# Rescheduling a two-layer graph-attention kernel: round planning, per-engine issue order and the second layer's tile order

A Trainium2 kernel in raw Bass, reviewed for correctness before it was run.

## The reference

~~~python
import numpy as np
import jax
import jax.numpy as jnp
def _softmax(x, axis=-1):
    return jax.nn.softmax(x, axis=axis)
def _gelu(x):
    return jax.nn.gelu(x, approximate=True)
def _silu(x):
    return jax.nn.silu(x)
def _sigmoid(x):
    return jax.nn.sigmoid(x)
def _layernorm(x, axis=-1, eps=1e-05):
    m = jnp.mean(x, axis=axis, keepdims=True)
    v = jnp.var(x, axis=axis, keepdims=True)
    return (x - m) / jnp.sqrt(v + eps)
def _scatter_add(tgt, idx, src, axis=0):
    return tgt.at[idx].add(src)
def _segment_sum(src, seg, n):
    return jax.ops.segment_sum(src, seg, n)
kernel_name = 'mk_adj_preln_d2_adj_r2_81eb5b'
def setup_inputs(seed: int=0):
    np.random.seed(seed)
    _w = jnp.asarray
    def _rec_inputs():
        import jax
        import jax.numpy as jnp
        _gk = jax.random.key(seed)
        x = -0.0005207 + 1.001 * jax.random.normal(jax.random.fold_in(_gk, 1), (8192, 128), jnp.float32)
        _w = (1.0 + jnp.arange(8192, dtype=jnp.float32)) ** (-0.5)
        _w = _w / _w.mean()
        _pij = jnp.clip(0.000488281 * _w[:, None] * _w[None, :], 0.0, 1.0)
        _a = jax.random.uniform(jax.random.fold_in(_gk, 2), (8192, 8192)) < _pij
        adj = _a.astype(jnp.int32)
        return (x, adj)
    x, adj = _rec_inputs()
    def _L0_gnn_setup():
        import jax, jax.numpy as jnp
        import numpy as np
        N = 4096
        D_IN = 128
        D_OUT = 128
        NEG_INF = -9000000000000000.0
        key = jax.random.key(seed)
        k1, k2, k3, k4 = jax.random.split(key, 4)
        node_features = jax.random.normal(k1, (N, D_IN), dtype=jnp.float32)
        adjacency_matrix = jax.random.randint(k2, (N, N), 0, 2, dtype=jnp.int32)
        W = jax.random.normal(k3, (D_OUT, D_IN), dtype=jnp.float32) / np.sqrt(D_IN)
        b_W = jnp.zeros((D_OUT,), dtype=jnp.float32)
        a_vec = jax.random.normal(k4, (2 * D_OUT,), dtype=jnp.float32) / np.sqrt(2 * D_OUT)
        b_a = jnp.zeros((1,), dtype=jnp.float32)
        return {'node_features': node_features, 'adjacency_matrix': adjacency_matrix, 'W': W, 'b_W': b_W, 'a_vec': a_vec, 'b_a': b_a}
    _L0_gnn_all = _L0_gnn_setup()
    _L0_gnn_in = {k: v for k, v in _L0_gnn_all.items() if k in ('W', 'b_W', 'a_vec', 'b_a')}
    del _L0_gnn_all
    def _L1_gnn_setup():
        import jax, jax.numpy as jnp
        import numpy as np
        N, F_IN, F_OUT = (4096, 128, 128)
        ALPHA = 0.2
        NEG = -9000000000000000.0
        key = jax.random.key(seed)
        k1, k2, k3, k4, k5 = jax.random.split(key, 5)
        h = jax.random.normal(k1, (N, F_IN), dtype=jnp.float32)
        adj = jax.random.randint(k2, (N, N), 0, 2, dtype=jnp.int32)
        W_w = jax.random.normal(k3, (F_IN, F_OUT), dtype=jnp.float32) / np.sqrt(F_IN)
        W_b = jax.random.normal(k4, (F_OUT,), dtype=jnp.float32) * 0.01
        a = jax.random.normal(k5, (2 * F_OUT, 1), dtype=jnp.float32) / np.sqrt(2 * F_OUT)
        return {'h': h, 'adj': adj, 'W_w': W_w, 'W_b': W_b, 'a': a}
    _L1_gnn_all = _L1_gnn_setup()
    _L1_gnn_in = {k: v for k, v in _L1_gnn_all.items() if k in ('W_w', 'W_b', 'a')}
    del _L1_gnn_all
    return {'x': x, 'adj': adj, 'L0_gnn_W': _L0_gnn_in['W'], 'L0_gnn_b_W': _L0_gnn_in['b_W'], 'L0_gnn_a_vec': _L0_gnn_in['a_vec'], 'L0_gnn_b_a': _L0_gnn_in['b_a'], 'L1_gnn_W_w': _L1_gnn_in['W_w'], 'L1_gnn_W_b': _L1_gnn_in['W_b'], 'L1_gnn_a': _L1_gnn_in['a']}
def reference(x, adj, L0_gnn_W, L0_gnn_b_W, L0_gnn_a_vec, L0_gnn_b_a, L1_gnn_W_w, L1_gnn_W_b, L1_gnn_a):
    import jax
    import jax.numpy as jnp
    def _L0_gnn_ref(node_features, adjacency_matrix, W, b_W, a_vec, b_a):
        import jax, jax.numpy as jnp
        import numpy as np
        N = 4096
        D_IN = 128
        D_OUT = 128
        NEG_INF = -9000000000000000.0
        h = node_features @ W.T + b_W
        a1, a2 = (a_vec[:D_OUT], a_vec[D_OUT:])
        e = (h @ a1)[:, None] + (h @ a2)[None, :] + b_a[0]
        e = jnp.where(e > 0, e, 0.2 * e)
        scores = jnp.where(adjacency_matrix > 0, e, jnp.float32(NEG_INF))
        attention = jax.nn.softmax(scores, axis=1)
        h_prime = attention @ h
        return h_prime
    def _L1_gnn_ref(h, adj, W_w, W_b, a):
        import jax, jax.numpy as jnp
        import numpy as np
        N, F_IN, F_OUT = (4096, 128, 128)
        ALPHA = 0.2
        NEG = -9000000000000000.0
        Wh = h @ W_w + W_b
        a1 = a[:F_OUT, 0]
        a2 = a[F_OUT:, 0]
        e = jax.nn.leaky_relu((Wh @ a1)[:, None] + (Wh @ a2)[None, :], negative_slope=ALPHA)
        attention = jnp.where(adj > 0, e, NEG)
        attention = jax.nn.softmax(attention, axis=1)
        h_prime = attention @ Wh
        return h_prime
    h = jnp.maximum(_layernorm(x, axis=-1), 0.0)
    x = x + _L0_gnn_ref(h, adj, L0_gnn_W, L0_gnn_b_W, L0_gnn_a_vec, L0_gnn_b_a)
    h = jnp.maximum(_layernorm(x, axis=-1), 0.0)
    x = x + _L1_gnn_ref(h, adj, L1_gnn_W_w, L1_gnn_W_b, L1_gnn_a)
    return x
_drawn_inputs = setup_inputs
def setup_inputs(seed=0):
    import zlib
    import numpy as np
    out = dict(_drawn_inputs(seed))
    spreads = {'L0_gnn_b_W': (0.0, 0.1)}
    factors = {'L1_gnn_W_b': 6.954}
    for name, (base, spread) in spreads.items():
        noise = np.random.default_rng([zlib.crc32(name.encode()), seed]).standard_normal(out[name].shape)
        drawn = base * np.exp(spread * noise) if base else spread * noise
        out[name] = jnp.asarray(drawn.astype(out[name].dtype))
    for name, factor in factors.items():
        out[name] = (out[name] * factor).astype(out[name].dtype)
    return out
~~~

## The kernel before

This version passed the check below.

Parts that the change does not touch are left out, as marked.

~~~python
import concourse.bass as bass
from concourse import mybir
from contextlib import ExitStack
import math
NODES = 8192
DIM = 128
LAYERS = 2
EPS = 1e-5
TILE = 128
TILES = NODES // TILE
ONE, POS_T, NEG_S = DIM, DIM + 1, DIM + 2
EXT = DIM + 3
TABLE = DIM + 2
LEAK = 0.2
NO_EDGE = 9e15
MAX_T, MAX_S, MAX_W, MAX_B = 16.0, 32.0, 1.0, 128.0
LIMITS = [MAX_W, MAX_B, MAX_S, MAX_T]
PLANES = 8
WORDS = NODES // PLANES
BANK = 512
QUARTERS = 4
QCOLS = NODES // QUARTERS
HALVES = 2
HCOLS = NODES // HALVES
ADJ_SLOTS = 4
ROW_C, OFF_C, END_C, SEL_C = 0, 1, 2, 3
EDGES_PER_ROW = 4
MARGIN = 4.0
LIST_SLOTS = 4
WEIGHT_SLOTS = 8
EXT_SLOTS = 4
X_SLOTS = 3
X_GROUP = 4
X_GROUPS = TILES // X_GROUP
NODE_ROUNDS = 7
DENSE_NODES = 4
DENSE_STEPS = TILES // DENSE_NODES
MASK_STEPS = 16
class EdgeList:
    def __init__(self, ident, tile, part, parts, cap, groups, chunks, base):
        self.id, self.tile, self.part, self.parts = ident, tile, part, parts
        self.cap, self.groups, self.chunks, self.base = cap, groups, chunks, base
        self.order = None
        self.first = None
def plan_lists():
    lists, base = [], 0
    for t in range(1, TILES):
        parts = 2 if t < 4 else 1
        cap = 32 if t < 8 else 24 if t < 20 else 16
        groups = 16 if t < 8 else 8
        mean = EDGES_PER_ROW * NODES * (math.sqrt(t + 1) - math.sqrt(t)) / math.sqrt(TILES) / parts
        chunks = math.ceil((mean + MARGIN * math.sqrt(mean)) / TILE)
        for part in range(parts):
            lists.append(EdgeList(len(lists), t, part, parts, cap, groups, chunks, base))
            base += chunks
    return lists, base
LISTS, CHUNKS = plan_lists()
EDGE_SLOTS = 0
for _e in LISTS:
    _e.first, EDGE_SLOTS = EDGE_SLOTS, EDGE_SLOTS + _e.cap
OF_TILE = [[e for e in LISTS if e.tile == t] for t in range(TILES)]
MAX_CHUNKS = max(e.chunks for e in LISTS)
MAX_CAP = max(e.cap for e in LISTS)
MAX_PICKS = max(e.cap * e.chunks for e in LISTS)
class Unit:
    def __init__(self, tile, lists):
        self.tile, self.lists = tile, lists
def plan_rounds():
    heavy, light = list(range(12)), list(range(12, TILES))
    order = light[-10:]
    rest = light[:-10]
    for i in range(12):
        order += [heavy[i]] + rest[3 * i:3 * i + 3]
    order += rest[36:]
    extract, n = {}, 0
    for k, t in enumerate(order):
        extract[k + 1] = OF_TILE[t]
        for e in OF_TILE[t]:
            e.order, e.round = n, k + 1
            n += 1
    first_dense = order.index(0) + 2
    waiting = [Unit(t, OF_TILE[t]) for t in order if t]
    sums, k, budget = {first_dense + DENSE_STEPS - 1: [Unit(0, [])]}, NODE_ROUNDS + 1, 0
    while waiting:
        budget = min(budget + 7, 14)
        lists = 0
        while waiting and waiting[0].lists[-1].round + 1 < k and lists + len(waiting[0].lists) <= 2:
            u = waiting[0]
            size = sum(e.chunks for e in u.lists)
            if k < TILES and budget < size and lists:
                break
            if k < TILES and budget < min(size, 14):
                break
            budget -= size
            lists += len(u.lists)
            sums.setdefault(k, []).append(waiting.pop(0))
        k += 1
    in_order = [Unit(t, OF_TILE[t]) for t in range(1, TILES)]
    in_order.insert(3 * DENSE_STEPS + 2, Unit(0, []))
    return order, extract, in_order, sums, k, first_dense
ORDER, EXTRACT, UNITS, SUMS, ROUNDS, FIRST_DENSE = plan_rounds()
TURN_0 = ORDER.index(0)
SUM_ORDER = [[u for k in range(ROUNDS) for u in SUMS.get(k, [])], UNITS]
FIRST_UNIT = [0, len(UNITS)]
U_OF = [{id(u): n for n, u in enumerate(us)} for us in SUM_ORDER]
FINISHED = [[u.tile for u in us] for us in SUM_ORDER]
F_OF = [{t: n for n, t in enumerate(ts)} for ts in FINISHED]
G_OF = []
for _us in SUM_ORDER:
    _n = len(G_OF) * len(LISTS)
    G_OF.append({e.id: _n + i for i, e in enumerate(e for u in _us for e in u.lists)})
GATHERED, SUMMED, _done, _slots = [{}, {}], [{}, {}], 0, [0] * LIST_SLOTS
for _l, _us in enumerate(SUM_ORDER):
    for _u in _us:
        for _e in _u.lists:
            _done += _e.chunks
            _slots[G_OF[_l][_e.id] % LIST_SLOTS] += _e.chunks
            SUMMED[_l][_e.id] = _done
            GATHERED[_l][_e.id] = _slots[G_OF[_l][_e.id] % LIST_SLOTS]
IN_ORDER = [[e for u in us for e in u.lists] for us in SUM_ORDER]
BY_G = IN_ORDER[0] + IN_ORDER[1]
def packs(k, q):
    steps = MASK_STEPS // QUARTERS - 1
    return QUARTERS * k + q + 1 + (steps * QUARTERS if k > TURN_0 else steps * (q + 1) if k == TURN_0 else 0)
NODES_OF_ROUND = [list(range(TILES * k // NODE_ROUNDS, TILES * (k + 1) // NODE_ROUNDS)) for k in range(NODE_ROUNDS)]
def gat_kernel(nc, x, adj, w_0, b_w_0, a_vec_0, b_a_0, w_1, b_w_1, a_1, out):
    F32, F16, BF16, I8, I32, FP8 = (mybir.dt.float32, mybir.dt.float16, mybir.dt.bfloat16, mybir.dt.int8, mybir.dt.int32,
                                     mybir.dt.float8e4)
    ALU, ACT, AX = mybir.AluOpType, mybir.ActivationFunctionType, mybir.AxisListType
    ds = bass.ds
    table = [nc.dram_tensor(f"node_table_{l}", (NODES, TABLE), F32, kind="Internal").ap() for l in range(LAYERS)]
    st_dram = [nc.dram_tensor(f"t_and_neg_s_{l}", (2, NODES), F32, kind="Internal").ap() for l in range(LAYERS)]
    x1_dram = nc.dram_tensor("x_after_layer_0", (NODES, DIM), F32, kind="Internal").ap()
    with ExitStack() as ctx:
        def sb(name, shape, dt):
            return ctx.enter_context(nc.sbuf_tensor(name, shape, dt))
        def ps(name, cols=BANK):
            return ctx.enter_context(nc.psum_tensor(name, [128, cols], F32))
        def sem(name):
            return ctx.enter_context(nc.semaphore(name))
        adj_sb = sb("adj_sb", [128, ADJ_SLOTS, HCOLS], I32)
        sign_bytes, gathered_bytes = 2 * NODES, LIST_SLOTS * MAX_CHUNKS * TABLE * 4
        work = sb("work", [128, sign_bytes + gathered_bytes], FP8)
        sign = work[:, 0:sign_bytes].rearrange("p (s c) -> p s c", s=2)
        gathered = work[:, sign_bytes:sign_bytes + gathered_bytes].bitcast(F32).rearrange("p (s c d) -> p s c d", s=LIST_SLOTS, d=TABLE)
# ... lines 146 to 171 left out
        row_of = sb("row_of", [128, CHUNKS], F32)
        degree = sb("degree", [128, len(LISTS)], F32)
        tile_degree = sb("tile_degree", [128, 2, 1], F32)
        true_degree = sb("true_degree", [128, QUARTERS * TILES], F32)
        overfull = sb("overfull", [128, len(LISTS)], F32)
        z = sb("z", [128, LIST_SLOTS, MAX_CHUNKS], F32)
        leaky = sb("leaky", [128, LIST_SLOTS, MAX_CHUNKS], F32)
# ... lines 179 to 218 left out
        bias = [sb(f"bias_{l}", [128, EXT], F32) for l in range(LAYERS)]
        n_limits = len(LIMITS)
        n_flags = LAYERS * n_limits + 3
        largest = sb("largest", [128, LAYERS * n_limits], F32)
# ... lines 223 to 262 left out
        N_CONST = 25 + PLANES
        x_src = [x, x1_dram]
        x_dst = [x1_dram, out]
        def tiles_of(units):
            return [u.tile for u in units]
        def lists_of(units):
            return [e for u in units for e in u.lists]
        def finish_index(l, t):
# ... lines 271 to 329 left out
        def _(pool):
# ... lines 331 to 354 left out
                pool.iota(list_hi[:, p, ROW_C:ROW_C + 1], pattern=[[1, 1]], base=1, channel_multiplier=1,
                          allow_small_or_imprecise_dtypes=True).then_inc(constants, 1)
            for b in range(PLANES):
                pool.memset(bit_word[:, b:b + 1], WORDS << b).then_inc(constants, 1)
            pool.wait_ge(constants, 16 + PLANES)
            pool.tensor_scalar(word_part[:], count_h[:, 0:WORDS], 1.0 / WORDS, 1.0, ALU.mult, ALU.mult).then_inc(constants, 1)
            pool.tensor_scalar(ident_h[:, 0, :], ident[:], 1.0, 1.0, ALU.mult, ALU.mult).then_inc(constants, 1)
            pool.wait_ge(constants, 18 + PLANES)
            for b in range(1, PLANES):
                pool.tensor_scalar(ident_h[:, b, :], ident[:], float(1 << b), 1.0, ALU.mult, ALU.mult).then_inc(constants, 1)
            nat_v = nat[:].rearrange("p (c t) -> p c t", c=2)
            def power(m):
                pool.wait_ge(var_done, m + 1)
                if m >= 2:
                    pool.wait_ge(ext_done, m - 1)
                pool.tensor_tensor(rstd[:, m % 2, :], var_eps[:, m % 2, :], minus_half[:], ALU.pow).then_inc(rstd_done, 1)
            def node_sums(l, t):
                m = node_index(l, t)
                pool.wait_ge(ext_done, m + 1)
                if m % TILES == 0:
                    if l:
                        pool.wait_ge(mean_ready, 1)
                        pool.wait_ge(s_ready, 1)
                    pool.tensor_copy(h_sum[:], ext[:, m % EXT_SLOTS, 0:DIM]).then_inc(summed_h, 1)
                else:
                    pool.wait_ge(summed_h, m)
                    pool.tensor_tensor(h_sum[:], h_sum[:], ext[:, m % EXT_SLOTS, 0:DIM], ALU.add).then_inc(summed_h, 1)
                pool.tensor_copy(nat_v[:, :, t:t + 1], ext[:, m % EXT_SLOTS, POS_T:NEG_S + 1].rearrange("p (c o) -> p c o", o=1)) \
                    .then_inc(st_kept, 1)
            def gather(l, e):
                g = G_OF[l][e.id]
                pool.wait_ge(list_ready, e.order + 1)
                if g >= LIST_SLOTS:
                    pool.wait_ge(chunk_summed, SUMMED[(g - LIST_SLOTS) // len(LISTS)][BY_G[g - LIST_SLOTS].id])
                for c in range(e.chunks):
                    pool.indirect_dma_start(out=gathered[:, g % LIST_SLOTS, c, :], out_offset=None, in_=table[l],
                                            in_offset=bass.IndirectOffsetOnAxis(ap=source[:, e.base + c:e.base + c + 1], axis=0)) \
                        .then_inc(rows_gathered[g % LIST_SLOTS], 16)
            for k in range(ROUNDS + 1):
                if k < NODE_ROUNDS:
                    for m in NODES_OF_ROUND[k]:
                        power(m)
                        if m:
                            node_sums(0, m - 1)
                if k == NODE_ROUNDS:
                    node_sums(0, TILES - 1)
                    wait_table(pool, 0)
                for t in tiles_of(SUMS.get(k - 2, [])):
                    node_sums(1, t)
                for t in tiles_of(SUMS.get(k - 1, [])):
                    power(node_index(1, t))
                for e in lists_of(SUMS.get(k + 1, [])):
                    gather(0, e)
            for t in tiles_of(SUMS.get(ROUNDS - 1, [])):
                node_sums(1, t)
            wait_table(pool, 1)
            for e in IN_ORDER[1]:
                gather(1, e)
        @block.tensor
        def _(pe):
            pe.wait_ge(weights_loaded, 7 * 16)
            pe.wait_ge(constants, 7)
            for l in range(LAYERS):
                pe.transpose((ps_t if l else ps_s)[:, 0:128], w_raw[l][:], ident[:]).then_inc(setup_pe, 1)
            pe.wait_ge(setup_dve, LAYERS)
            w_oi = [w_raw[0], w_tr[1]]
            for l in range(LAYERS):
                pe.matmul(ps_h[:, 8 * l:8 * l + 3], w_oi[l][:], id_and_a[l][:, DIM:EXT], start=True, stop=True) \
                  .then_inc(setup_pe, 1)
                pe.matmul(acc[l][:, 0:EXT], b_wide[l], id_and_a[l], start=True, stop=True).then_inc(setup_pe, 1)
            pe.wait_ge(setup_dve, LAYERS + 1)
            pe.wait_ge(constants, N_CONST)
            def pack(k, q):
                pe.wait_ge(cast_done, QUARTERS * k + q + 1)
                if q == 0:
                    if k:
                        before_it = OF_TILE[ORDER[k - 1]]
                        if before_it:
                            pe.wait_ge(tops_done, before_it[-1].order + 1)
                        else:
                            pe.wait_ge(mask_kept, MASK_STEPS)
                    for h in range(2):
                        pe.matmul(packed[:, BANK * h:BANK * (h + 1)], ident_h[:, 0, :], word_part[:, BANK * h:BANK * (h + 1)],
                                  start=True, stop=False, skip_group_check=True)
                for b in range(PLANES // QUARTERS * q, PLANES // QUARTERS * (q + 1)):
                    for h in range(2):
                        first = WORDS * b + BANK * h
                        mm = pe.matmul(packed[:, BANK * h:BANK * (h + 1)], ident_h[:, b, :], sign[:, k % 2, first:first + BANK],
                                       start=False, stop=(b == PLANES - 1), skip_group_check=True)
                mm.then_inc(pack_done, 1)
            def turn_mask(q):
                pe.wait_ge(cast_done, QUARTERS * TURN_0 + q + 1)
                for j in range(MASK_STEPS // QUARTERS * q, MASK_STEPS // QUARTERS * (q + 1)):
                    if j == 0:
                        pe.wait_ge(tops_done, OF_TILE[ORDER[TURN_0 - 1]][-1].order + 1)
                    if j >= 2:
                        pe.wait_ge(mask_kept, j - 1)
                    for c in range(BANK // TILE):
                        first = BANK * j + TILE * c
                        mm = pe.matmul(packed[:, BANK * (j % 2) + TILE * c:BANK * (j % 2) + TILE * (c + 1)],
                                       sign[:, TURN_0 % 2, first:first + TILE], ident_h[:, 0, :], start=True, stop=True,
                                       skip_group_check=True)
                    mm.then_inc(pack_done, 1)
            def pack_or_turn(k, q):
                if k == TURN_0:
                    turn_mask(q)
# ... lines 461 to 467 left out
            def dense_sum(l, g):
# ... lines 469 to 474 left out
                for c in range(DENSE_NODES):
                    mm = pe.matmul(dense_acc[:, 0:DIM + 1], dense_w[:, TILE * c:TILE * (c + 1)], dense_h[:, n % 2, c, 0:DIM + 1],
                                   start=(g == 0 and c == 0), stop=False, skip_group_check=True)
                mm.then_inc(dense_summed, 1)
            def offsets(e):
# ... lines 480 to 495 left out
            def spread_s(l, units):
                lists = lists_of(units)
                if not lists:
                    return
# ... lines 500 to 517 left out
            def sum_unit(l, u):
# ... lines 519 to 527 left out
                for e in u.lists:
                    g = G_OF[l][e.id]
                    pe.wait_ge(rows_gathered[g % LIST_SLOTS], 16 * GATHERED[l][e.id])
                    for c in range(e.chunks):
                        w = SUMMED[l][e.id] - e.chunks + c
                        pe.wait_ge(weighted, w + 1)
                        pe.matmul(acc[n % 2][:, 0:DIM + 1], weights[:, w % WEIGHT_SLOTS, :], gathered[:, g % LIST_SLOTS, c, 0:DIM + 1],
                                  start=False, stop=(e is u.lists[-1] and c == e.chunks - 1), skip_group_check=True).then_inc(chunk_summed, 1)
            def turn(m):
                pe.wait_ge(centred_done, m + 1)
                if m >= TILES:
                    pe.wait_ge(mean_kept, 1)
                if m:
                    pe.wait_ge(copied, m)
                if m > TILES:
                    pe.wait_ge(ext_done, m)
                pe.transpose(ps_t[:, 0:DIM], centred[:, m % 2, :], ident[:]).then_inc(turned, 1)
            def project(m):
                pe.wait_ge(copied, m + 1)
                if m:
                    pe.wait_ge(ext_done, m)
                pe.matmul(dense_bank(m)[:, 0:EXT], centred_t[:, m % 2, :], w_ext[m // TILES][:], start=True, stop=True).then_inc(projected, 1)
            def close_nodes(l):
                pe.wait_ge(summed_h, TILES * (l + 1))
                pe.wait_ge(copied, TILES * (l + 1))
                pe.wait_ge(ext_done, TILES * (l + 1))
                pe.matmul(ps_t[:, 0:DIM], averager[:], h_sum[:], start=True, stop=True).then_inc(mean_ready, 1)
            for k in range(ROUNDS + 1):
                units, fresh = SUMS.get(k, []), [node_index(1, t) for t in tiles_of(SUMS.get(k - 1, []))]
                lists = EXTRACT.get(k, [])
                if k < NODE_ROUNDS:
                    if k == 0:
                        turn(0)
                    ms = NODES_OF_ROUND[k]
                    for q in range(QUARTERS):
                        for m in ms[len(ms) * q // QUARTERS:len(ms) * (q + 1) // QUARTERS]:
                            project(m)
                            if m + 1 < TILES:
                                turn(m + 1)
                        pack(k, q)
                    for e in lists:
                        offsets(e)
                        turn_list(e)
                    continue
                if k == NODE_ROUNDS:
                    close_nodes(0)
                    spread_s_row(0)
                pack_or_turn(k, 0)
                for e in lists[:1]:
                    if e.parts == 1:
                        offsets(e)
                pack_or_turn(k, 1)
                if fresh:
                    turn(fresh[0])
                pack_or_turn(k, 2)
                for e in lists[:1]:
                    if e.parts > 1:
                        offsets(e)
                    turn_list(e)
                if fresh:
                    project(fresh[0])
                pack_or_turn(k, 3)
                spread_s(0, SUMS.get(k + 1, []))
                if dense_step_of(k) is not None:
                    dense_sum(0, dense_step_of(k))
                for u in units:
                    sum_unit(0, u)
                for m in fresh[1:]:
                    turn(m)
                    project(m)
                for e in lists[1:]:
                    offsets(e)
                    turn_list(e)
            close_nodes(1)
            pe.wait_ge(broken_known, 1)
            pe.wait_ge(mean_kept, 2)
            pe.matmul(ps_t[:, 0:n_flags], averager[:], broken[:], start=True, stop=True).then_inc(broken_counted, 1)
            spread_s_row(1)
            spread_s(1, UNITS[:1])
            for i, u in enumerate(UNITS):
                spread_s(1, UNITS[i + 1:i + 2])
                sum_unit(1, u)
                if i % 3 == 2 and i // 3 < DENSE_STEPS:
                    dense_sum(1, i // 3)
        @block.scalar
        def _(act):
            def cast(k, q):
                n = HALVES * k + q // 2
                act.wait_ge(adj_loaded[n % ADJ_SLOTS], 16 * (n // ADJ_SLOTS + 1))
                if k >= 2:
                    act.wait_ge(pack_done, packs(k - 2, q))
                t, part = ORDER[k], q % 2
                nc.scalar.activation(sign[:, k % 2, QCOLS * q:QCOLS * (q + 1)], adj_sb[:, n % ADJ_SLOTS, QCOLS * part:QCOLS * (part + 1)],
                                     ACT.Relu, saturate=False, accum_out=true_degree[:, QUARTERS * t + q:QUARTERS * t + q + 1]).then_inc(cast_done, 1)
            def keep_mask(j):
                act.wait_ge(pack_done, packs(TURN_0 - 1, QUARTERS - 1) + j + 1)
                nc.scalar.activation(mask_t[:, BANK * j:BANK * (j + 1)], packed[:, BANK * (j % 2):BANK * (j % 2 + 1)], ACT.Sign,
                                     saturate=False, accum_out=mask_degree[:, j:j + 1]).then_inc(mask_kept, 1)
            def load_dense(l, g):
                n = DENSE_STEPS * l + g
                if g == 0:
                    wait_table(act, l)
                if n == 0:
                    act.wait_ge(centred_done, TILES)
                if n >= 2:
                    act.wait_ge(dense_summed, n - 1)
                rows = table[l].rearrange("(t p) d -> p t d", p=TILE)
                act.dma_start(dense_h[:, n % 2, :, :], rows[:, DENSE_NODES * g:DENSE_NODES * (g + 1), :]).then_inc(dense_loaded[n % 2], 16)
            def dense_prob(l, g):
# ... lines 637 to 652 left out
            def exp(l, e):
                g = G_OF[l][e.id]
                act.wait_ge(leaky_done, g + 1)
                if g >= LIST_SLOTS:
                    act.wait_ge(weighted, SUMMED[(g - LIST_SLOTS) // len(LISTS)][BY_G[g - LIST_SLOTS].id])
                nc.scalar.activation(prob[:, g % LIST_SLOTS, 0:e.chunks], leaky[:, g % LIST_SLOTS, 0:e.chunks], ACT.Exp).then_inc(prob_done, 1)
            def node_0(m):
                if m == 0:
                    copy_turned(0)
                if m + 1 < TILES:
                    copy_turned(m + 1)
                    if (m + 1) % X_GROUP == X_GROUP - 1 and (m + 1) // X_GROUP + X_SLOTS < X_GROUPS:
                        load_x((m + 1) // X_GROUP + X_SLOTS)
                if m:
                    store_table(act, 0, m - 1)
            def cast_ahead(k, q):
                if k + 1 < TILES:
                    cast(k + 1, q)
            for q in range(QUARTERS):
                cast(0, q)
            for k in range(ROUNDS + 1):
                units, fresh = SUMS.get(k, []), tiles_of(SUMS.get(k - 1, []))
                if k < NODE_ROUNDS:
                    ms = NODES_OF_ROUND[k]
                    for q in range(QUARTERS):
                        for m in ms[len(ms) * q // QUARTERS:len(ms) * (q + 1) // QUARTERS]:
                            node_0(m)
                        cast_ahead(k, q)
                    continue
                if k == NODE_ROUNDS:
                    store_table(act, 0, TILES - 1)
                if k == NODE_ROUNDS:
                    keep_s_row(0)
                def cast_or_keep(q):
                    cast_ahead(k, q)
                    if k == TURN_0:
                        for j in range(MASK_STEPS // QUARTERS * q, MASK_STEPS // QUARTERS * (q + 1)):
                            keep_mask(j)
                cast_or_keep(0)
                for e in lists_of(units):
                    exp(0, e)
                if dense_step_of(k) is not None:
                    dense_prob(0, dense_step_of(k))
                cast_or_keep(1)
                for t in fresh:
                    store_x_new(act, 0, t)
                for t in fresh[:1]:
                    copy_turned(node_index(1, t))
                cast_or_keep(2)
                for t in tiles_of(SUMS.get(k - 2, [])):
                    store_table(act, 1, t)
                for t in tiles_of(SUMS.get(k, [])):
                    load_x_old(act, 0, t)
                cast_or_keep(3)
                for t in fresh[1:]:
                    copy_turned(node_index(1, t))
                if dense_step_of(k + 1) is not None:
                    load_dense(0, dense_step_of(k + 1))
            for t in tiles_of(SUMS.get(ROUNDS - 1, [])):
                store_table(act, 1, t)
            keep_s_row(1)
            load_dense(1, 0)
            load_dense(1, 1)
            for i, u in enumerate(UNITS):
                for e in u.lists:
                    exp(1, e)
                if i % 3 == 2 and i // 3 < DENSE_STEPS:
                    dense_prob(1, i // 3)
                    if i // 3 + 2 < DENSE_STEPS:
                        load_dense(1, i // 3 + 2)
        @block.vector
        def _(dve):
            steps = [0]
            def step(ins):
                steps[0] += 1
                ins.then_inc(dve_steps, 1)
                return steps[0]
            def settle(n=None):
                dve.wait_ge(dve_steps, steps[0] if n is None else n)
            def node_stats(m):
                if m >= TILES:
                    dve.wait_ge(x_done, m - TILES + 1)
                else:
                    dve.wait_ge(x_loaded[(m // X_GROUP) % X_SLOTS], 16 * (m // X_GROUP // X_SLOTS + 1))
                if m >= 2:
                    dve.wait_ge(mean_done, m - 1)
                nc.vector.bn_stats(stats[:, m % 2, :], x_of(m)).then_inc(stats_done, 1)
            def node_mean(m):
                dve.wait_ge(stats_done, m + 1)
                if m >= 2:
                    dve.wait_ge(centred_done, m - 1)
                    dve.wait_ge(var_done, m - 1)
                nc.vector.bn_aggr(mean_var[:, m % 2, :], stats[:, m % 2, :]).then_inc(mean_done, 1)
            def node_centre(m):
                dve.wait_ge(mean_done, m + 1)
                if m >= 2:
                    dve.wait_ge(turned, m - 1)
                nc.vector.tensor_scalar(centred[:, m % 2, :], x_of(m), mean_var[:, m % 2, 0:1], 0.0, ALU.subtract, ALU.max) \
                    .then_inc(centred_done, 1)
# ... lines 752 to 911 left out
            def leak(l, e):
# ... lines 913 to 917 left out
                nc.vector.scalar_tensor_tensor(out=leaky[:, slot, 0:e.chunks], in0=z[:, slot, 0:e.chunks], scalar=LEAK,
                                               in1=z[:, slot, 0:e.chunks], op0=ALU.mult, op1=ALU.max).then_inc(leaky_done, 1)
            def mark_lone(l, u):
                n = finish_index(l, u.tile)
                ids = [e.id for e in OF_TILE[u.tile]]
                if ids:
                    dve.wait_ge(degree_known, OF_TILE[u.tile][-1].order + 1)
                    of_tile = degree[:, ids[0]:ids[0] + 1]
                else:
                    of_tile = degree_0[:, 0:1]
                if len(ids) > 1:
                    step(nc.vector.tensor_reduce(tile_degree[:, n % 2, :], degree[:, ids[0]:ids[-1] + 1], AX.X, ALU.add))
                    settle()
# ... lines 931 to 933 left out
                nc.vector.tensor_scalar(lone[:, n % 2, :], ident[:], of_tile, None, ALU.is_gt).then_inc(lone_done, 1)
            def weigh(l, e):
                g = G_OF[l][e.id]
                slot = g % LIST_SLOTS
# ... lines 938 to 988 left out
            def open_layer(l):
                dve.wait_ge(st_kept, TILES * (l + 1))
                t_all, neg_s = nat[:, 0:TILES], nat[:, TILES:2 * TILES]
                if l:
                    dve.wait_ge(s_spread, len(LISTS))
                    dve.wait_ge(dense_summed, DENSE_STEPS)
                nc.vector.tensor_scalar(dense_w[:, 0:TILE], ident[:], nat[:, TILES:TILES + 1], float(-NODES), ALU.mult, ALU.mult) \
# ... lines 996 to 1045 left out
            def choose_pending():
                while pending:
                    choose_sources(pending.pop())
            def rest_of(e):
# ... lines 1050 to 1054 left out
            for k in range(ROUNDS + 1):
                units, done = SUMS.get(k, []), SUMS.get(k - 1, [])
                lists, fresh = EXTRACT.get(k, []), [node_index(1, t) for t in tiles_of(done)]
                if k < NODE_ROUNDS:
                    for e in lists:
# ... lines 1060 to 1076 left out
                choose_pending()
                if lists_of(units):
                    dve.wait_ge(s_spread, G_OF[0][lists_of(units)[-1].id] + 1)
                for e in lists_of(units):
                    add_s_and_t(0, e)
                if k == TURN_0 + 1:
                    dve.wait_ge(cast_done, QUARTERS * (TURN_0 + 1))
                    step(nc.vector.tensor_reduce(degree_0[:, 0:1], true_degree[:, 0:QUARTERS], AX.X, ALU.add))
                for u in done:
                    invert(0, u)
                for e in lists_of(units):
                    leak(0, e)
                for u in done:
                    finish(0, u)
                dense_step = dense_step_of(k)
                if dense_step is not None:
                    dense_scores(0, dense_step)
                for e in head:
                    word_tops(e)
                for m in fresh:
                    node_stats(m)
                for e in head:
                    read_words(e)
                for m in fresh:
                    node_mean(m)
                for e in head:
                    read_word(e)
                for m in fresh:
                    node_centre(m)
                for e in head:
                    read_bits(e)
                    read_columns(e)
                    edge_keys(e)
                    edge_tops(e)
                    count_edges(e)
                if dense_step is not None:
                    dense_mask(0, dense_step)
                for u in units:
                    mark_lone(0, u)
                for e in head:
                    spread_rows(e)
                    pending.append(e)
                for e in lists_of(units):
                    weigh(0, e)
                for m in fresh:
                    node_ext(m)
                for e in lists[1:]:
                    rest_of(e)
            open_layer(1)
            mark_broken()
            choose_path()
            def scores(u):
                if u.lists:
                    dve.wait_ge(s_spread, G_OF[1][u.lists[-1].id] + 1)
                for e in u.lists:
                    add_s_and_t(1, e)
                for e in u.lists:
                    leak(1, e)
            scores(UNITS[0])
            for i, u in enumerate(UNITS):
                mark_lone(1, u)
                if i % 3 == 2 and i // 3 < DENSE_STEPS:
                    dense_scores(1, i // 3)
                if i + 1 < len(UNITS):
                    scores(UNITS[i + 1])
                for e in u.lists:
                    weigh(1, e)
                if i:
                    invert(1, UNITS[i - 1])
                    finish(1, UNITS[i - 1])
                if i % 3 == 2 and i // 3 < DENSE_STEPS:
                    dense_mask(1, i // 3)
            invert(1, UNITS[-1])
            finish(1, UNITS[-1])
        fast_path.close()
        h_all = member[:, 0:NODES * 4].bitcast(F32).rearrange("p (t d) -> p t d", d=DIM)
        score = adj_sb[:, 2:4, :].rearrange("p s c -> p (s c)").bitcast(F32)
        t_wide = work[:, 0:NODES * 4].bitcast(F32)
        adj_rows = adj_sb[:, 0:2, :].rearrange("p s c -> p (s c)")
        limit = adj_rows.bitcast(F32)
        row_max, row_sum, row_scale = tile_degree[:, 0, :], tile_degree[:, 1, :], rden[:, 0, :]
        scalar_of = nat[:, TILES:2 * TILES]
        class GeneralSems:
            def __init__(self, l):
                self.x_loaded, self.x_normal, self.scaled = sem(f"gx_loaded_{l}"), sem(f"gx_normal_{l}"), sem(f"gx_scaled_{l}")
                self.node_steps, self.turned, self.copied = sem(f"gnode_steps_{l}"), sem(f"gturned_{l}"), sem(f"gcopied_{l}")
                self.projected, self.node_done = sem(f"gprojected_{l}"), sem(f"gnode_done_{l}")
                self.nat_turned, self.nat_copied = sem(f"gnat_turned_{l}"), sem(f"gnat_copied_{l}")
                self.st_stored, self.t_loaded = sem(f"gst_stored_{l}"), sem(f"gt_loaded_{l}")
                self.rows_loaded, self.row_steps = sem(f"grows_loaded_{l}"), sem(f"grow_steps_{l}")
                self.shifted, self.exp_done = sem(f"gshifted_{l}"), sem(f"gexp_done_{l}")
                self.p_turned, self.p_copied, self.p_used = sem(f"gp_turned_{l}"), sem(f"gp_copied_{l}"), sem(f"gp_used_{l}")
                self.x_done, self.x_stored = sem(f"gx_done_{l}"), sem(f"gx_stored_{l}")
        G = [GeneralSems(l) for l in range(LAYERS)]
        general_block = ctx.enter_context(nc.Block())
        def in_order(eng, counter, base, steps):
            done = [0]
            def step(ins):
                done[0] += 1
                assert done[0] <= steps
                ins.then_inc(counter, 1)
                eng.wait_ge(counter, base + done[0])
                eng.nop(nofuse=True)
            return step
        @general_block.sync
        def _(sp):
            with sp.If(sp.value_load(use_general[0:1, 0:1]) > 0):
                for l in range(LAYERS):
                    g = G[l]
                    with sp.Fori(0, TILES) as t:
                        sp.dma_start(x_old[:, 0, :], x_src[l][ds(t * TILE, TILE), :]).then_inc(g.x_loaded, 16)
                        sp.wait_ge(g.node_done, t + 1)
                        sp.nop(nofuse=True)
                    sp.wait_ge(g.nat_copied, 1)
                    sp.dma_start(st_dram[l].rearrange("c (t m) -> (c t) m", m=TILE), nat_t[:]).then_inc(g.st_stored, 16)
                    sp.wait_ge(g.st_stored, 16)
                    sp.dma_start(t_wide, st_dram[l][0, :].partition_broadcast(128)).then_inc(g.t_loaded, 16)
                    with sp.Fori(0, TILES) as t:
# ... lines 1195 to 1261 left out
        def _(dve):
            node_steps, row_steps = 5, 7
            with dve.If(dve.value_load(use_general[0:1, 0:1]) > 0):
                for l in range(LAYERS):
                    g = G[l]
                    with dve.Fori(0, TILES) as t:
                        step = in_order(dve, g.node_steps, node_steps * t, node_steps)
                        dve.wait_ge(g.x_loaded, 16 * t + 16)
                        dve.nop(nofuse=True)
# ... lines 1271 to 1289 left out
                    with dve.Fori(0, TILES) as t:
                        step = in_order(dve, g.row_steps, row_steps * t, row_steps)
                        dve.wait_ge(g.rows_loaded, 32 * t + 32)
                        dve.nop(nofuse=True)
# ... lines 1294 to 1311 left out
_INS = ['x', 'adj', 'L0_gnn_W', 'L0_gnn_b_W', 'L0_gnn_a_vec', 'L0_gnn_b_a', 'L1_gnn_W_w', 'L1_gnn_W_b', 'L1_gnn_a']
def kernel(**inputs):
# ... lines 1314 to 1319 left out
    for name in _INS:
        a = _np.ascontiguousarray(inputs[name])
        arrays[f"in_{name}_dram"] = a
        args.append(nc.dram_tensor(f"in_{name}_dram", a.shape, _mybir.dt.from_np(a.dtype), kind="ExternalInput").ap())
    args.append(nc.dram_tensor("out_0_dram", (NODES, DIM), _mybir.dt.float32, kind="ExternalOutput").ap())
# ... lines 1325 to 1328 left out
~~~

## The change

The change aims to shorten stalls in the software pipeline without touching the arithmetic. The minimum lag between an edge list's extraction and its use grows by one round. Row gathers are issued ahead of the node bookkeeping on the Pool engine, old rows are loaded a round earlier, and the tensor engine finishes more adjacency packing before it turns fresh nodes and lists. Layer 1 visits tiles in the extraction order, and its vector loop is regrouped so that each unit's scores, the previous unit's finish and the unit's weights follow one another.

~~~diff
--- before.py
+++ after.py
@@ -83,9 +83,9 @@
     sums, k, budget = {first_dense + DENSE_STEPS - 1: [Unit(0, [])]}, NODE_ROUNDS + 1, 0
     while waiting:
         budget = min(budget + 7, 14)
         lists = 0
-        while waiting and waiting[0].lists[-1].round + 1 < k and lists + len(waiting[0].lists) <= 2:
+        while waiting and waiting[0].lists[-1].round + 2 < k and lists + len(waiting[0].lists) <= 2:
             u = waiting[0]
             size = sum(e.chunks for e in u.lists)
             if k < TILES and budget < size and lists:
                 break
@@ -94,9 +94,9 @@
             budget -= size
             lists += len(u.lists)
             sums.setdefault(k, []).append(waiting.pop(0))
         k += 1
-    in_order = [Unit(t, OF_TILE[t]) for t in range(1, TILES)]
+    in_order = [Unit(t, OF_TILE[t]) for t in order if t]
     in_order.insert(3 * DENSE_STEPS + 2, Unit(0, []))
     return order, extract, in_order, sums, k, first_dense
 ORDER, EXTRACT, UNITS, SUMS, ROUNDS, FIRST_DENSE = plan_rounds()
 TURN_0 = ORDER.index(0)
@@ -398,14 +398,14 @@
                             node_sums(0, m - 1)
                 if k == NODE_ROUNDS:
                     node_sums(0, TILES - 1)
                     wait_table(pool, 0)
+                for e in lists_of(SUMS.get(k + 1, [])):
+                    gather(0, e)
                 for t in tiles_of(SUMS.get(k - 2, [])):
                     node_sums(1, t)
                 for t in tiles_of(SUMS.get(k - 1, [])):
                     power(node_index(1, t))
-                for e in lists_of(SUMS.get(k + 1, [])):
-                    gather(0, e)
             for t in tiles_of(SUMS.get(ROUNDS - 1, [])):
                 node_sums(1, t)
             wait_table(pool, 1)
             for e in IN_ORDER[1]:
@@ -576,18 +576,18 @@
                 for e in lists[:1]:
                     if e.parts == 1:
                         offsets(e)
                 pack_or_turn(k, 1)
+                pack_or_turn(k, 2)
                 if fresh:
                     turn(fresh[0])
-                pack_or_turn(k, 2)
+                pack_or_turn(k, 3)
                 for e in lists[:1]:
                     if e.parts > 1:
                         offsets(e)
                     turn_list(e)
                 if fresh:
                     project(fresh[0])
-                pack_or_turn(k, 3)
                 spread_s(0, SUMS.get(k + 1, []))
                 if dense_step_of(k) is not None:
                     dense_sum(0, dense_step_of(k))
                 for u in units:
@@ -700,9 +700,9 @@
                     copy_turned(node_index(1, t))
                 cast_or_keep(2)
                 for t in tiles_of(SUMS.get(k - 2, [])):
                     store_table(act, 1, t)
-                for t in tiles_of(SUMS.get(k, [])):
+                for t in tiles_of(SUMS.get(k + 1, [])):
                     load_x_old(act, 0, t)
                 cast_or_keep(3)
                 for t in fresh[1:]:
                     copy_turned(node_index(1, t))
@@ -1131,20 +1131,18 @@
                 for e in u.lists:
                     add_s_and_t(1, e)
                 for e in u.lists:
                     leak(1, e)
-            scores(UNITS[0])
             for i, u in enumerate(UNITS):
-                mark_lone(1, u)
+                scores(u)
                 if i % 3 == 2 and i // 3 < DENSE_STEPS:
                     dense_scores(1, i // 3)
-                if i + 1 < len(UNITS):
-                    scores(UNITS[i + 1])
-                for e in u.lists:
-                    weigh(1, e)
                 if i:
                     invert(1, UNITS[i - 1])
                     finish(1, UNITS[i - 1])
+                mark_lone(1, u)
+                for e in u.lists:
+                    weigh(1, e)
                 if i % 3 == 2 and i // 3 < DENSE_STEPS:
                     dense_mask(1, i // 3)
             invert(1, UNITS[-1])
             finish(1, UNITS[-1])
~~~

## The check

The check is the build for the chip, then a run in the instruction-level simulator with its race detector on. The run must end, and the outputs must be finite and agree with the reference within bounds. The ways it can end:

A. it passes
B. a data race: two accesses to the same memory (SBUF, PSUM or DRAM) that nothing orders, a PSUM bank conflict among them
C. a semaphore race: a wait that different increments can meet, or an increment or clear that is not ordered with a wait and can change what the wait sees
D. deadlock or hang: instructions wait on each other for ever, whether the build finds the cycle, the simulator stops, or the run times out
E. NaN or inf turns up in an output or on the way
F. wrong values: finite, but they differ from the reference by more than the check allows
G. a read of memory that was never written or still holds another tile's data, or an access out of bounds
H. the build refuses the kernel: no space, an operand or instruction that the hardware rules do not allow, or a check of the builder such as low-precision accumulation
I. the chip stops the program with an error

## The review, before the run

No shape, dtype or formula changes. What can break is queue order against semaphore waits, so the moved statements come first.

**Plan numbers.** `order` begins 54..63, then 0, so `TURN_0` is 10 and `first_dense` is 12. Tiles 54 to 57 need 3 chunks each. With `round + 2 < k`, k=8 has budget 7 and takes 54 and 55. At k=9 the budget is 8 and it takes 56 and 57. `SUMS[10]` is [58, 59]. In round 10, `fresh` therefore stands for tiles 56 and 57 on both PE and ACT.

**PE against ACT in round 10 (least trust).** In this round `pack_or_turn` runs `turn_mask(q)`, four steps per quarter. It has a two-bank handshake: `if j >= 2: pe.wait_ge(mask_kept, j - 1)`. PE now issues `pack_or_turn(k, 1)`, `pack_or_turn(k, 2)`, and only then `turn(fresh[0])`.

ACT still issues `cast_or_keep(1)`, `store_x_new`, `copy_turned(node_index(1, t))` for `fresh[:1]`, then `cast_or_keep(2)`.

- After `cast_or_keep(1)`, `keep_mask` 0..7 have run and `mask_kept` is 8.
- In `turn_mask(2)`, j=8 needs 7 and j=9 needs 8, so both pass. j=10 needs 9.
- The ninth increment is `keep_mask(8)`, inside `cast_or_keep(2)`. ACT reaches it only after `copy_turned(66)`.
- `copy_turned` is not shown, but it copies the transpose out of `ps_t`, so it must wait for `turned` to reach 67.
- That increment comes from `turn(fresh[0])`, which PE now holds behind `turn_mask(2)`.

PE waits for ACT and ACT waits for PE. In the old order the turn came before quarter 2. Quarter 1 needs `mask_kept` of at most 6, which `cast_or_keep(1)` supplies. Ordinary rounds are unaffected, because `pack(k, 2)` needs only a cast issued one ACT round earlier.

**`load_x_old` a round earlier.** The slot count of `x_old` is not shown. With two slots, ACT round 9 loads finishes 4 and 5, which must wait for finishes 2 and 3 in DVE round 10. DVE must first complete `node_ext` of 55 in round 9. That needs the ACT copy for `fresh[1:]`, which is queued behind the load. With so few slots this would be a second cycle, one round earlier; four slots would avoid it. Coverage is sound: k+1 starts at 8, the first sum round.

**Pool order.** `gather` for `SUMS[k+1]` waits for the list four back. At most two lists per round puts that list in `SUMS[k-1]` or earlier. Its sums need `weigh` of DVE round k-1, not the `power` now queued behind the gather. Safe.

**`list_ready`.** Lists are chosen in the DVE round after extraction at the latest. The larger lag only adds slack.

**Layer 1 order.** `G_OF`, `SUMMED`, `GATHERED` and `F_OF` are all rebuilt from `SUM_ORDER`, so slots and counts follow the new `UNITS`. Unit 0 sits at index 50, and the last dense step is at i=47. Safe.

**Layer 1 DVE loop.** PE does `spread_s(U[i+1])` before `sum_unit(U[i])`. DVE's `scores(u)` needs the spread of U[i], issued one PE iteration earlier, and the gathered rows. `invert` and `finish` of U[i-1] need `sum_unit(U[i-1])`, whose weights were made an iteration before. A unit with more than 8 chunks recycles `weights` while PE is already summing it. No cycle found.

**Dense path.** `dense_scores`, `dense_prob`, `dense_mask` and `dense_sum` keep their relative order, and the mask is still last in its iteration. Safe.

**Races, bounds, numerics.** No wait was removed and no buffer size changed. Summation order within a tile is unchanged. The hidden sync code's layer 1 reads of `x1_dram` in the new order carry a small residual risk.

Chances: A 3%, B 2%, C 1%, D 91%, E 0.5%, F 1%, G 0.5%, H 0.5%, I 0.5%.

Forecast: D

## The result

The version deadlocked.

~~~text
DeadlockException: Deadlock detected!
simulate(): machine quiescent with 21 timeline(s) still parked — deadlock:
  core 0 I-113: parked on SemWait { wait: SyncWait { sync_type: semaphore, id: 111, ant_name: Some("cast_done"), wait_mode: sem_ge_imm, wait_value: Some(48), wait_reg: None }, receive_overhead_ns: 0 }
  core 0 I-11608: parked on SemWait { wait: SyncWait { sync_type: semaphore, id: 135, ant_name: Some("turned"), wait_mode: sem_ge_imm, wait_value: Some(67), wait_reg: None }, receive_overhead_ns: 4 }
  core 0 I-1235: parked on SemWait { wait: SyncWait { sync_type: semaphore, id: 159, ant_name: Some("chunk_summed"), wait_mode: sem_ge_imm, wait_value: Some(15), wait_reg: None }, receive_overhead_ns: 8 }
  core 0 I-15226: parked on SemWait { wait: SyncWait { sync_type: semaphore, id: 137, ant_name: Some("projected"), wait_mode: sem_ge_imm, wait_value: Some(67), wait_reg: None }, receive_overhead_ns: 11 }
  core 0 I-4533: parked on DeviceAcquire { device: Engine { engine: PE, component: WAIT_STAGE }, role: OTHER, parts: DeviceParts { mask: 65535, mode: 0 } }
  core 0 I-4533: parked on SemWait { wait: SyncWait { sync_type: semaphore, id: 113, ant_name: Some("mask_kept"), wait_mode: sem_ge_imm, wait_value: Some(9), wait_reg: None }, receive_overhead_ns: 29 }
  core 0 I-4534: parked on DeviceAcquire { device: Engine { engine: PE, component: WAIT_STAGE }, role: OTHER, parts: DeviceParts { mask: 65535, mode: 0 } }
  core 0 I-4535: parked on DeviceAcquire { device: Engine { engine: PE, component: WAIT_STAGE }, role: OTHER, parts: DeviceParts { mask: 65535, mode: 0 } }
  core 0 I-4536: parked on DeviceAcquire { device: Engine { engine: PE, component: WAIT_STAGE }, role: OTHER, parts: DeviceParts { mask: 65535, mode: 0 } }
  core 0 I-4538: parked on DeviceAcquire { device: Engine { engine: PE, component: WAIT_STAGE }, role: OTHER, parts: DeviceParts { mask: 65535, mode: 0 } }
  core 0 I-4539: parked on DeviceAcquire { device: Engine { engine: PE, component: WAIT_STAGE }, role: OTHER, parts: DeviceParts { mask: 65535, mode: 0 } }
  core 0 I-4540: parked on DeviceAcquire { device: Engine { engine: PE, component: WAIT_STAGE }, role: OTHER, parts: DeviceParts { mask: 65535, mode: 0 } }
  core 0 I-4541: parked on DeviceAcquire { device: Engine { engine: PE, component: WAIT_STAGE }, role: OTHER, parts: DeviceParts { mask: 65535, mode: 0 } }
  Core 0: PE waits for ACT, ACT waits for PE.
  The program has branches, so an instruction said to be still to come may never run.
[cut]
~~~

## The repair

A later version passed the same check. Against the failing version:

~~~diff
--- before.py
+++ after.py
@@ -690,21 +690,21 @@
                             keep_mask(j)
                 cast_or_keep(0)
                 for e in lists_of(units):
                     exp(0, e)
                 if dense_step_of(k) is not None:
                     dense_prob(0, dense_step_of(k))
                 cast_or_keep(1)
                 for t in fresh:
                     store_x_new(act, 0, t)
+                cast_or_keep(2)
                 for t in fresh[:1]:
                     copy_turned(node_index(1, t))
-                cast_or_keep(2)
                 for t in tiles_of(SUMS.get(k - 2, [])):
                     store_table(act, 1, t)
                 for t in tiles_of(SUMS.get(k + 1, [])):
                     load_x_old(act, 0, t)
                 cast_or_keep(3)
                 for t in fresh[1:]:
                     copy_turned(node_index(1, t))
                 if dense_step_of(k + 1) is not None:
                     load_dense(0, dense_step_of(k + 1))
~~~

## Why

The fault is a cycle between the PE and ACT queues in round 10, the round of `TURN_0`. It comes from one move in the change: on PE, `turn(fresh[0])` now stands after `pack_or_turn(k, 2)`, while ACT still has `copy_turned` for `fresh[:1]` ahead of `cast_or_keep(2)`.

**What round 10 holds.** `order` starts with tiles 54..63 and then 0, so `TURN_0` is 10. `SUMS[8]` is [54, 55] and `SUMS[9]` is [56, 57], so `fresh` in round 10 begins with tile 56. It is third in finish order, so its layer 1 node index is 64 + 2 = 66. In this round `pack_or_turn` calls `turn_mask`, which waits on ACT with `if j >= 2: pe.wait_ge(mask_kept, j - 1)`.

**Code order on each engine.**
- PE: `pack_or_turn(k, 1)`, then `pack_or_turn(k, 2)` (j = 8..11), then `turn(fresh[0])`.
- ACT: `cast_or_keep(1)`, then `store_x_new`, then `copy_turned(node_index(1, t))` for `fresh[:1]`, then `cast_or_keep(2)` (`keep_mask` 8..11).

**Events.** After `cast_or_keep(1)`, `keep_mask` 0..7 have run and `mask_kept` is 8. PE passes j = 8 (needs 7) and j = 9 (needs 8), then stops at j = 10, which needs 9. The ninth increment is `keep_mask(8)`, in ACT's `cast_or_keep(2)`, and that stands after `copy_turned(66)`. ACT is stopped there on `turned` >= 67. The 67th increment is PE's `turn(66)`, which stands after the stopped `turn_mask(2)`.

The tool reports both of these waits, among others: `mask_kept` with `wait_value: Some(9)` and `turned` with `wait_value: Some(67)`, and "PE waits for ACT, ACT waits for PE." The `WAIT_STAGE` entries name I-4533, the same instruction that waits on `mask_kept`, and later ids, which fit PE instructions queued behind it.

**The other semaphore waits printed (the list is cut) fit the cycle.**
- `chunk_summed` 15 is the running count through tile 58 (five lists of 3 chunks), which PE sums later in round 10. It fits Pool's gather for tile 62, four lists on.
- `projected` 67 fits DVE's `node_ext(66)`, since PE's `project(66)` comes after the stall.
- `cast_done` 48 needs `cast(11, 3)`, in ACT's `cast_or_keep(3)`. It fits a load that reuses an adjacency slot.

The waiting lines for the last two are left out above, so those readings are inferred.

**The repair.** It moves ACT's `cast_or_keep(2)` ahead of `copy_turned` for `fresh[:1]`. `keep_mask(8)` then needs only PE's step j = 8, which is already done. `mask_kept` reaches 9, `turn_mask(2)` runs to its end, PE issues `turn(66)`, and ACT's copy gets its 67. Quarter 3 fits as well: PE needs `mask_kept` 13 at j = 14, and `cast_or_keep(3)` stands behind a copy that PE has already fed. No wait was removed, so this cures the cycle and does not silence the check.

Every line of the change stays in the repaired version, the moved `turn(fresh[0])` included. The others are the `round + 2` lag, the Pool order, `load_x_old` a round earlier, `pack_or_turn(k, 3)` ahead of `project`, the layer 1 order and the DVE loop. None of them is part of this fault. Ordinary rounds do not have this cycle, because `pack(k, 2)` needs only a cast that ACT issued one round earlier. Putting PE's `turn` back before quarter 2 and keeping the rest should also break the cycle (not run).

**Not settled.** The body of `copy_turned` is left out, so its wait is known only from the tool's value 67. The runs give no timings, so whether the new order saves time is open.

## On a chip

It would hang on a chip too: both waits are real semaphore waits whose increments stand later in the other engine's stream. This rests on the code's order and on the Trainium skill's page "Debugging Trainium Hangs", which names unsatisfiable semaphore waits as a cause of kernel hangs; its page "TensorE: Matmul & The Clock Gate" says only weight loads are pulled ahead on TensorE, so the later transpose could not overtake the stopped matmuls.

## The review in hindsight

The review was right, and the tool's two values match its count. The deciding step was to put both engines' orders for round 10 side by side and count `mask_kept`: "j=10 needs 9" against "ACT reaches it only after `copy_turned(66)`". It also saw that only the `TURN_0` round is exposed.

One suspicion stayed conditional: with two `x_old` slots, the earlier `load_x_old` "would be a second cycle, one round earlier". The runs close it. ACT got past round 9's load to the copy of node 66, and the repaired version passes with that load where the change put it. The slot count is in lines left out, so the review could not have closed it from the code.

## What to carry to other kernels

When a statement moves on one engine's in-order queue, write out the other engine's order for the same round and check each pair of increments and waits that the move crosses. Do this for the special rounds too: here `pack` needed only an earlier cast, while `turn_mask` in the same slot was a two-bank handshake that needed ACT's answer within the round. If a producer is moved behind such a handshake, check whether the engine that answers it still has the consumer queued ahead of its answers; if so, move the consumer behind them or put the producer back, and count the waits again.
